# A change to a kernel

A Trainium2 kernel in raw Bass. Each change is traced through the code before it is run; then its result is given, and at the end why.

## The inputs

From the reference program:

~~~python
kernel_name = 'mk_conv_preact_d4_conv_nhwc192_9daa61'
~~~

The reference program's inputs, by name, type and shape:

~~~text
x: float32 [8, 56, 56, 192]
L0_conv_p_w: float32 [576, 192]
L0_conv_p_b: float32 [576]
L0_conv_q_w: float32 [576, 192]
L0_conv_q_b: float32 [576]
L0_conv_v_w: float32 [576, 192]
L0_conv_v_b: float32 [576]
L0_conv_o_w: float32 [192, 576]
L0_conv_o_b: float32 [192]
L0_conv_slope: float32 [1, 576]
L0_conv_t1_w0: float32 [32, 1]
L0_conv_t1_b0: float32 [32]
L0_conv_t1_ws: float32 [3, 32, 32]
L0_conv_t1_bs: float32 [3, 32]
L0_conv_t1_wo: float32 [576, 32]
L0_conv_t1_bo: float32 [576]
L0_conv_t2_w0: float32 [32, 1]
L0_conv_t2_b0: float32 [32]
L0_conv_t2_ws: float32 [3, 32, 32]
L0_conv_t2_bs: float32 [3, 32]
L0_conv_t2_wo: float32 [576, 32]
L0_conv_t2_bo: float32 [576]
L1_conv_p_w: float32 [576, 192]
L1_conv_p_b: float32 [576]
L1_conv_q_w: float32 [576, 192]
L1_conv_q_b: float32 [576]
L1_conv_v_w: float32 [576, 192]
L1_conv_v_b: float32 [576]
L1_conv_o_w: float32 [192, 576]
L1_conv_o_b: float32 [192]
L1_conv_slope: float32 [1, 576]
L1_conv_t1_w0: float32 [32, 1]
L1_conv_t1_b0: float32 [32]
L1_conv_t1_ws: float32 [3, 32, 32]
L1_conv_t1_bs: float32 [3, 32]
L1_conv_t1_wo: float32 [576, 32]
L1_conv_t1_bo: float32 [576]
L1_conv_t2_w0: float32 [32, 1]
L1_conv_t2_b0: float32 [32]
L1_conv_t2_ws: float32 [3, 32, 32]
L1_conv_t2_bs: float32 [3, 32]
L1_conv_t2_wo: float32 [576, 32]
L1_conv_t2_bo: float32 [576]
L2_conv_in_proj_w: float32 [192, 384]
L2_conv_conv_w: float32 [192, 1, 3, 3]
L2_conv_conv_b: float32 [192]
L2_conv_x_proj_w: float32 [4, 192, 44]
L2_conv_dt_w: float32 [4, 12, 192]
L2_conv_dt_b: float32 [4, 192]
L2_conv_A_logs: float32 [4, 192, 16]
L2_conv_Ds: float32 [4, 192]
L2_conv_ln_g: float32 [192]
L2_conv_ln_b: float32 [192]
L2_conv_out_w: float32 [192, 192]
L3_conv_kernel: float32 [7, 12, 16, 16]
~~~

## The kernel

This version passes the check below. Parts that the changes do not touch are left out, as marked.

~~~python
from contextlib import ExitStack
import concourse.bass as bass
from concourse import mybir
F32 = mybir.dt.float32
F32R = mybir.dt.float32r
BF16 = mybir.dt.bfloat16
ALU = mybir.AluOpType
ACT = mybir.ActivationFunctionType
BATCH, SIDE, CH = 8, 56, 192
TOK = SIDE * SIDE
HALF = CH // 2
D1 = 3 * CH
GROUPS = D1 // HALF
CHUNK = 8 * SIDE
NCHUNK = TOK // CHUNK
LAGS = 2 * SIDE
GN_EPS = 1e-5
BANK = 512
# ... lines 19 to 22 left out
class Pool:
# ... lines 24 to 27 left out
    def ps(self, name, shape, dt=F32):
        return self.ctx.enter_context(self.nc.psum_tensor(f"{self.tag}.{name}", shape, dt))
    def sem(self, name):
        return self.sems.enter_context(self.nc.semaphore(f"{self.tag}.{name}"))
# ... lines 32 to 36 left out
def toeplitz_taps(nc, sems, tag, mlp, slope, rpe, consts, taps_dram):
    m = Pool(nc, sems, tag)
    with m.ctx:
# ... lines 40 to 49 left out
        ph = m.ps("ph", [32, 2, BANK])
        pa = m.ps("pa", [HALF, 2, BANK])
# ... lines 52 to 107 left out
        def _(dve):
# ... lines 109 to 111 left out
            dve.tensor_scalar(sl[:], sl[:], 1.0 - 0.95, 0.95, ALU.mult, ALU.add).then_inc(clipped, 1)
            dve.wait_ge(decayed, GROUPS)
            for k in range(2):
                for g in range(GROUPS):
                    n = GROUPS * k + g
                    dve.wait_ge(tap_ready, n + 1)
                    dve.scalar_tensor_tensor(out=taps[:, k, g, :], in0=pa[:, n % 2, 0:LAGS], scalar=bo[:, k, g:g + 1],
                                             in1=decay[:, g, :], op0=ALU.add, op1=ALU.mult).then_inc(tap_done, 1)
def tno_layer(nc, sems, tag, x_in, x_out, weights, out_w, out_b, tables, consts, taps=None, later=None):
    m = Pool(nc, sems, tag)
    with m.ctx:
        x_res = m.sb("x_res", [HALF, 2, 2, TOK])
        xt = m.sb("xt", [128, XTILES, TOK], F32R)
        p_all = m.sb("p_all", [HALF, TOK])
        qv = m.sb("qv", [HALF, TOK])
# ... lines 127 to 150 left out
        p_proj = m.ps("p_proj", [128, 2, BANK])
        p_turn = m.ps("p_turn", [128, 4, BANK])
        p_back, p_toe = p_turn[:, 0:2, :], p_turn[:, 2:4, :]
        p_out = m.ps("p_out", [128, 2, BANK])
# ... lines 155 to 192 left out
        def copy_turned(copy, n):
            k = 4 * (n % HTURNS)
            squares = p_turn[0:SIDE, n % 4, 0:4 * HALF].rearrange("p (e c) -> p e c", e=4)
            return copy((xw if n < HTURNS else xh)[:, :, k:k + 4].rearrange("p c e -> p e c"), squares)
        def copy_toeplitz(copy, n):
            return copy(xw[:, 8 * n:8 * n + 8, :],
                        p_toe[0:SIDE, n % 2, 0:CHUNK].rearrange("p (c h) -> p c h", c=8))
        def steady(eng):
            eng.sem_inc(passed, 1)
        block = m.ctx.enter_context(nc.Block())
        @block.sync
        def _(sp):
            sp.sem_inc(x_stored, 16)
# ... lines 206 to 228 left out
        def _(pool):
# ... lines 230 to 232 left out
            def add_bias(b):
                pool.wait_ge(scaled, b * (2 * len(PIECES)) + 2 * len(PIECES))
                steady(pool)
                for j in range(2):
                    image = x_res[:, bass.ds(b % 2, 1), j, :].rearrange("p a n -> p (a n)")
                    pool.tensor_tensor(image, image, ob[:, j:j + 1].to_broadcast([HALF, TOK]), ALU.add)\
                        .then_inc(biased, 1)
            def make_tables(gs):
                for g in gs:
# ... lines 242 to 244 left out
                    pool.sem_inc(tables_made, 1)
# ... lines 246 to 262 left out
        def _(pe):
            pe.wait_ge(const_in, 48)
            pe.wait_ge(gap_zero, 2)
            pe.sem_inc(toe_ready, 1)
            pe.sem_inc(out_ready, 1)
# ... lines 268 to 353 left out
        def _(act):
            act.sem_inc(silu_done, 1)
            act.wait_ge(gap_zero, 2)
            with act.Fori(0, BATCH) as b:
# ... lines 358 to 367 left out
                with act.Fori(0, GROUPS) as g:
# ... lines 369 to 387 left out
                    for n in range(0, TURNS, 2):
                        act.wait_ge(turn_ready, turn0 + (n + 1))
                        copy_turned(act.copy, n).then_inc(turned[0], 1)
                    for t in P_TURNED:
                        silu_p(t)
                    for n in range(0, TOES, 2):
                        act.wait_ge(toe_ready, toe0 + (n + 1))
                        copy_toeplitz(act.copy, n).then_inc(toe_done[0], 1)
# ... lines 396 to 398 left out
        def _(dve):
            dve.sem_inc(po_done, 1)
            dve.sem_inc(added, 1)
# ... lines 402 to 415 left out
            with dve.Fori(0, BATCH) as b:
# ... lines 417 to 433 left out
                own(dve.tensor_tensor(m2[:], mv[:, :, 0], mv[:, :, 0], ALU.mult))
# ... lines 435 to 437 left out
                own(dve.tensor_tensor(m2[:], gs[:, 0:4:2], gs[:, 0:4:2], ALU.mult))
# ... lines 439 to 442 left out
                own(dve.scalar_tensor_tensor(out=shift[:], in0=gs[:, 0:4:2], scalar=-1.0, in1=rstd[:],
                                             op0=ALU.mult, op1=ALU.mult))
# ... lines 445 to 460 left out
                with dve.Fori(0, GROUPS) as g:
# ... lines 462 to 466 left out
                    for t in range(NCHUNK):
                        dve.wait_ge(silu_done, silu0 + (2 * t + 2))
                        dve.tensor_tensor(qv[:, t * CHUNK:(t + 1) * CHUNK], sq[:, t % 2, :], sv[:, t % 2, :],
                                          ALU.mult).then_inc(qv_done, 1)
# ... lines 471 to 476 left out
                    def times_p(t):
# ... lines 478 to 480 left out
                        dve.tensor_tensor(po[:, t % 2, :], p_back[0:HALF, t % 2, 0:CHUNK],
                                          p_all[:, t * CHUNK:(t + 1) * CHUNK], ALU.mult).then_inc(po_done, 1)
# ... lines 483 to 496 left out
def conv_layer(nc, sems, tag, x_in, x_out, taps_w, consts):
    m = Pool(nc, sems, tag)
    PADDED = SIDE + 2
    with m.ctx:
        x_res = m.sb("x_res", [HALF, 2, 2, TOK])
        xt = m.sb("xt", [128, 2, XTILES, PADDED, PADDED], F32R)
        whole = m.sb("whole", [128, TOK])
# ... lines 504 to 514 left out
        p_stat = m.ps("p_stat", [128, BANK])
        p_conv = m.ps("p_conv", [128, 4, BANK])
# ... lines 517 to 533 left out
        def steady(eng):
            eng.sem_inc(passed, 1)
# ... lines 536 to 539 left out
        def _(sp):
            sp.sem_inc(x_stored, 16)
# ... lines 542 to 563 left out
        def _(pe):
            pe.wait_ge(const_in, 16)
            pe.sem_inc(conv_ready, 1)
# ... lines 567 to 611 left out
        def _(dve):
            dve.sem_inc(added, 1)
            def stats(b):
# ... lines 615 to 630 left out
                own(dve.tensor_tensor(m2[:], mv[:, :, 0], mv[:, :, 0], ALU.mult))
# ... lines 632 to 634 left out
                own(dve.tensor_tensor(m2[:], gs[:, 0:4:2], gs[:, 0:4:2], ALU.mult))
# ... lines 636 to 639 left out
                dve.scalar_tensor_tensor(out=shift[:], in0=gs[:, 0:4:2], scalar=-1.0, in1=rstd[:],
                                         op0=ALU.mult, op1=ALU.mult).then_inc(step, 1)
# ... lines 642 to 688 left out
            add(BATCH - 1, range(OUTS))
PAIRS = 4
STATES, DIRS, RANK = 16, 4, 12
LN_EPS = 1e-5
SPAN = 784
HSPAN = SPAN // 2
RING = 4
NSPAN = TOK // SPAN
PADDED = SIDE + 2
MIX = [[(0, 0), (1, 2)], [(0, 1), (2, 2)], [(3, 0), (4, 1), (5, 2)]]
V_CONV, V_CB, V_G, V_B, V_D, V_DT, V_A, V_END = 0, 9, 10, 11, 12, 16, 20, 84
def scan_layer(nc, sems, tag, x_in, x_out, ap, z_dram, consts):
    m = Pool(nc, sems, tag)
    with m.ctx:
        U_SIZE = 16128
        u = m.sb("u", [128, U_SIZE])
        def view(at, *shape, dt=F32):
            n = 1
            for s in shape:
                n *= s
            words = n if dt is F32 else n // 2
            assert at + words <= U_SIZE
            v = u[:, at:at + words]
            if dt is not F32:
                v = v.bitcast(dt)
            if len(shape) == 2:
                return v.rearrange("p (a b) -> p a b", a=shape[0])
            if len(shape) == 3:
                return v.rearrange("p (a b c) -> p a b c", a=shape[0], b=shape[1])
            return v
        xn = view(0, 3, TOK)
        pad = view(3 * TOK, PADDED, PADDED)
        sel_f = u[0:96, 0:3 * STATES * 128].rearrange("p (a b c) -> p a b c", a=3, b=STATES)
        zs = view(U_SIZE - 2 * CHUNK, 2, CHUNK)
        f = view(0, TOK)
        rest = view(TOK, TOK)
        part = [view(2 * TOK + i * TOK // 2, TOK, dt=BF16) for i in range(3)]
        one_e = view(7 * TOK // 2, TOK)
        t_ln = view(9 * TOK // 2, 2, 2 * CHUNK)
        db = view(TOK, RING, SPAN)
# ... lines 729 to 735 stand in the diff
        zc, xr, oc = (view((15 + 6 * i) * CHUNK, 6, CHUNK) for i in range(3))
        xc = m.sb("xc", [128, 3, TOK])
        y = m.sb("y", [128, 3, TOK])
        d = m.sb("d", [128, TOK])
        du = m.sb("du", [128, TOK])
        bs = m.sb("bs", [96, TOK], BF16)
        cs = m.sb("cs", [96, TOK], BF16)
        sel = m.sb("sel", [96, 3, STATES, 128], BF16)
        ln1 = m.sb("ln1", [128, 1])
        state = m.sb("state", [128, STATES])
        vec = m.sb("vec", [128, 3, V_END])
        dsum = m.sb("dsum", [128, 3])
        dtb = m.sb("dtb", [128, 3 * DIRS])
        nega = m.sb("nega", [128, 3 * DIRS * STATES])
        ident = m.sb("ident", [128, 128])
        w_ssm, w_z, w_gn, w_ln, w_out = (m.sb(n, [128, 6, 128]) for n in ("w_ssm", "w_z", "w_gn", "w_ln", "w_out"))
        w_x = m.sb("w_x", [128, 3, 128])
        w_spread = m.sb("w_spread", [128, 3, 128])
        w_dt = m.sb("w_dt", [128, 128])
        bn = m.sb("bn", [128, 3, NCHUNK, 6])
        mv = m.sb("mv", [128, 3, 2])
        m2 = m.sb("m2", [128, 3])
        gs = m.sb("gs", [128, 6])
        gv = m.sb("gv", [128, 3])
        rstd = m.sb("rstd", [128, 3])
        shift = m.sb("shift", [128, 3])
        ps = m.ps("ps", [128, 8, BANK])
        passed = m.sem("passed")
        const_in = m.sem("const_in")
        exp_made = m.sem("exp_made")
        made2 = m.sem("made2")
        made = m.sem("made")
        x_loaded = m.sem("x_loaded")
        step = m.sem("step")
        gn_ready = m.sem("gn_ready")
        rstd_done = m.sem("rstd_done")
        normed = m.sem("normed")
        mix_ready = m.sem("mix_ready")
        mix_out = m.sem("mix_out")
        z_stored = [m.sem(f"z_stored{i}") for i in range(2)]
        bordered = m.sem("bordered")
        tap_done = m.sem("tap_done")
        xc_done = m.sem("xc_done")
        y_init = m.sem("y_init")
        wx_in = m.sem("wx_in")
        wdt_in = m.sem("wdt_in")
        f_ready = m.sem("f_ready")
        f_out = m.sem("f_out")
        split = m.sem("split")
        gathered = m.sem("gathered")
        dt_ready = m.sem("dt_ready")
        sp_done = m.sem("sp_done")
# ... lines 788 to 794 stand in the diff
        scanned = m.sem("scanned")
        kept = m.sem("kept")
        hc_done = m.sem("hc_done")
        y_ready = m.sem("y_ready")
        y_added = m.sem("y_added")
        fin_in = m.sem("fin_in")
        mean_ready = m.sem("mean_ready")
        var_ready = m.sem("var_ready")
        inv_ready = m.sem("inv_ready")
        share_ready = m.sem("share_ready")
        dev_done = m.sem("dev_done")
        inv_step = m.sem("inv_step")
        gate_step = m.sem("gate_step")
        squared = m.sem("squared")
        rooted = m.sem("rooted")
        out_done = m.sem("out_done")
        x_stored = [m.sem(f"x_stored{i}") for i in range(2)]
        MIXES = 6 * NCHUNK
        ZUSES = (11, 10)
        OUSES = (4, 3)
        STEPS, TAPS9, SPLITS, GATES = 10, 9, 8, 5
        GATHER = 12 * 16
        TILE_N = NSPAN * STATES
        CONSTS = 9
        DPIECES = [(lo, min(lo + 2, NCHUNK)) for lo in range(0, NCHUNK, 2)]
        ND = len(DPIECES)
        assert SPAN <= 2 * CHUNK
        def steady(eng):
            eng.sem_inc(passed, 1)
        def image_view(flat, k):
            return flat.rearrange("p (h w) -> p h w", w=SIDE) if k < 2 else flat.rearrange("p (h w) -> p w h", w=SIDE)
        def scan_view(flat, k):
            g = image_view(flat, k)
            return g[:, ::-1, ::-1] if k % 2 else g
        def tile(t, i):
            return t[:, bass.ds(i, 1), :].rearrange("p a n -> p (a n)")
        def image_parts(dram, pr, place, lo=0, n=TOK):
            for e in range(2):
                row = dram[bass.ds(2 * pr + e, 1), :, lo:lo + n]
                yield place(e), row[:, 0:128, :].rearrange("a p n -> (a p) n")
                yield place(2)[64 * e:64 * e + 64, :], row[:, 128:CH, :].rearrange("a p n -> (a p) n")
        block = m.ctx.enter_context(nc.Block())
        @block.sync
        def _(sp):
            for place, src in ((sel_f, ap["c_sel"]), (ident[:], consts["ident"]), (vec[:], ap["L2_vec"]),
                               (w_ssm[:], ap["L2_ssm"]), (w_z[:], ap["L2_z"]), (w_gn[:], ap["c_mixgn"]),
                               (w_ln[:], ap["c_mixln"]), (w_out[:], ap["L2_out"]), (w_spread[:], ap["c_spread"])):
                sp.dma_start(place, src).then_inc(const_in, 16)
            sp.wait_ge(made, 1)
            with sp.Fori(0, PAIRS) as pr:
                sp.wait_ge(out_done, pr * NCHUNK + 1)
                for s in range(2):
                    sp.wait_ge(x_stored[s], pr * (64 * OUSES[s]) + 64)
                for place, src in image_parts(x_in, pr, lambda i: xn[:, i, :]):
                    sp.dma_start(place, src).then_inc(x_loaded, 16)
                for n in range(3 * NCHUNK):
                    i, t = n // NCHUNK, n % NCHUNK
                    sp.wait_ge(mix_out, pr * MIXES + (2 * NCHUNK * i + NCHUNK + t + 2))
                    sp.dma_start(z_dram[bass.ds(pr, 1), :, i, t * CHUNK:(t + 1) * CHUNK]
                                 .rearrange("a p n -> (a p) n"), zs[:, n % 2, :]).then_inc(z_stored[n % 2], 16)
                for k in range(DIRS):
                    it = sp.snap(pr * DIRS + k)
                    sp.wait_ge(dt_ready, it * (3 * NCHUNK) + 1)
                    sp.dma_start(w_x[:], ap["L2_x"][k]).then_inc(wx_in, 16)
                    def load_dt(i):
                        sp.wait_ge(dt_ready, it * (3 * NCHUNK) + i * NCHUNK + 1)
                        sp.dma_start(w_dt[:], ap["L2_dt"][k][bass.ds(i, 1), :, :].rearrange("a p n -> (a p) n"))\
                          .then_inc(wdt_in, 16)
                    load_dt(0)
                    sp.wait_ge(split, it * SPLITS + SPLITS)
                    sp.wait_ge(y_ready, it * (3 * TILE_N) + RING)
                    for dst, row in ((bs, 32), (cs, 48)):
                        for e in range(2):
                            for i in range(3):
                                at = 48 * e + 16 * i
                                sp.dma_start(dst[at:at + 16, :],
                                             part[i][64 * e + row:64 * e + row + 16, :]).then_inc(gathered, 16)
# ... lines 872 to 877 stand in the diff
                    s = t % 2
                    sp.dma_start(zc[:, 3 * s:3 * s + 3, :],
                                 z_dram[bass.ds(pr, 1), :, :, t * CHUNK:(t + 1) * CHUNK]
                                 .rearrange("a p i n -> (a p) i n")).then_inc(fin_in, 16)
                    for place, src in image_parts(x_in, pr, lambda i: xr[:, 3 * s + i, :], t * CHUNK, CHUNK):
                        sp.dma_start(place, src).then_inc(fin_in, 16)
                load(0)
                for t in range(NCHUNK):
                    s = t % 2
                    if t + 1 < NCHUNK:
                        sp.wait_ge(fin_in, pr * (80 * NCHUNK) + 80 * (t + 1))
                        if t >= 1:
                            sp.wait_ge(out_done, pr * NCHUNK + t + 1)
                        load(t + 1)
                    sp.wait_ge(out_done, pr * NCHUNK + t + 2)
                    for place, dst in image_parts(x_out, pr, lambda i: oc[:, 3 * s + i, :], t * CHUNK, CHUNK):
                        sp.dma_start(dst, place).then_inc(x_stored[s], 16)
            for s in range(2):
                sp.wait_ge(x_stored[s], 64 * OUSES[s] * PAIRS + 64)
# ... lines 897 to 903 stand in the diff
                for s in range(2):
                    pool.wait_ge(x_stored[s], pr * (64 * OUSES[s]) + 64)
                steady(pool)
                pool.memset(pad[:], 0.0).then_inc(bordered, 1)
                with pool.Fori(0, DIRS) as k:
                    it = pool.snap(pr * DIRS + k)
                    split0 = pool.snap(it * SPLITS)
                    for q, (lo, hi) in enumerate(((0, 3), (3, NCHUNK))):
                        span = slice(lo * CHUNK, hi * CHUNK)
                        pool.wait_ge(f_out, it * NCHUNK + hi)
                        steady(pool)
                        pool.tensor_copy(part[0][:, span], f[:, span]).then_inc(split, 1)
                        pool.wait_ge(split, split0 + (4 * q + 1))
                        pool.tensor_tensor(rest[:, span], f[:, span], part[0][:, span], ALU.subtract).then_inc(split, 1)
                        pool.wait_ge(split, split0 + (4 * q + 2))
                        steady(pool)
                        pool.tensor_copy(part[1][:, span], rest[:, span]).then_inc(split, 1)
                        pool.wait_ge(split, split0 + (4 * q + 3))
                        pool.tensor_tensor(part[2][:, span], rest[:, span], part[1][:, span], ALU.subtract)\
                            .then_inc(split, 1)
                    with pool.Fori(0, 3 * NSPAN) as c:
                        n0 = pool.snap((it * (3 * NSPAN) + c) * STATES)
                        for n in range(STATES):
                            r = n % RING
# ... lines 928 to 937 stand in the diff
            pe.sem_inc(y_ready, RING)
            pe.wait_ge(const_in, 16 * CONSTS)
            pe.wait_ge(made, 1)
            def mix(w, src, out_of, i):
                for q, (w_i, s_i) in enumerate(MIX[i]):
                    mm = pe.matmul(out_of, w[:, w_i, :], src(s_i), start=(q == 0), stop=(q == len(MIX[i]) - 1))
                return mm
            with pe.Fori(0, PAIRS) as pr:
                pe.wait_ge(out_done, pr * NCHUNK + 1)
                pe.wait_ge(step, pr * STEPS + 4)
                for i in range(3):
                    mm = mix(w_gn, lambda s: mv[:, s, :], ps[:, 7, 2 * i:2 * i + 2], i)
                mm.then_inc(gn_ready, 1)
                pe.wait_ge(normed, pr * 3 + 3)
                out0 = pe.snap(pr * MIXES)
                for n in range(MIXES):
                    i, q = n // (2 * NCHUNK), n % (2 * NCHUNK)
                    t = q % NCHUNK
                    if n >= 4:
                        pe.wait_ge(mix_out, out0 + (n - 4 + 2))
                    mix(w_ssm if q < NCHUNK else w_z, lambda s: xn[:, s, t * CHUNK:(t + 1) * CHUNK],
                        ps[:, n % 4, 0:CHUNK], i).then_inc(mix_ready, 1)
                for k in range(DIRS):
                    it = pe.snap(pr * DIRS + k)
                    pe.wait_ge(wx_in, it * 16 + 16)
                    pe.wait_ge(xc_done, pr * 3 + 3)
                    for t in range(NCHUNK):
                        if t >= 2:
                            pe.wait_ge(f_out, it * NCHUNK + (t - 1))
                        for i in range(3):
                            mm = pe.matmul(ps[:, t % 2, 0:CHUNK], w_x[:, i, :],
                                           scan_view(xc[:, i, :], k)[:, 8 * t:8 * t + 8, :],
                                           start=(i == 0), stop=(i == 2))
                        mm.then_inc(f_ready, 1)
                    pe.wait_ge(f_out, it * NCHUNK + NCHUNK)
                    steady(pe)
                    with pe.Fori(0, 3) as i:
                        ti = pe.snap(it * 3 + i)
                        sp0 = pe.snap(ti * (4 * ND))
                        pe.wait_ge(wdt_in, ti * 16 + 16)
                        for t in range(NCHUNK):
                            if t >= 4 and t % 2 == 0:
                                pe.wait_ge(sp_done, sp0 + (3 * (t // 2 - 2) + 2))
                            pe.matmul(ps[:, t % 4, 0:CHUNK], w_dt[:], f[:, t * CHUNK:(t + 1) * CHUNK],
                                      start=True, stop=True).then_inc(dt_ready, 1)
                        pe.wait_ge(sp_done, sp0 + 3 * ND)
                        pe.wait_ge(gathered, it * GATHER + GATHER)
                        steady(pe)
                        def spread(rows, c, n, bank):
                            at = (c + n // STATES) * SPAN
                            for h in range(2):
                                mm = pe.matmul(ps[:, bank + h, 0:HSPAN],
                                               sel[:, bass.ds(i, 1), n % STATES, :].rearrange("p a m -> p (a m)"),
                                               rows[:, bass.ds(at + h * HSPAN, HSPAN)], start=True, stop=True)
                            return mm
                        def b_row(c, n, n0):
                            if n >= 2:
                                pe.wait_ge(b_done, n0 + (n - 1))
                                steady(pe)
# ... lines 997 to 1003 stand in the diff
                            n0 = pe.snap((ti * NSPAN + c) * STATES)
                            def share(n):
                                pe.wait_ge(hc_done, n0 + (n + 1 + RING))
                                if n == 0:
                                    pe.wait_ge(y_added, ti * NSPAN + c + 1)
                                for h in range(2):
                                    mm = pe.matmul(ps[:, 6 + h, 0:HSPAN], ident[:],
                                                   hc[:, n % RING, h * HSPAN:(h + 1) * HSPAN],
                                                   start=(n == 0), stop=(n == STATES - 1))
                                mm.then_inc(y_ready, 1)
                            for n in range(STATES):
                                if n + 3 < STATES or not last:
                                    b_row(c, n + 3, n0)
                                if n + 2 < STATES or not last:
                                    c_row(c, n + 2, n0)
                                share(n)
                        first = pe.snap(ti * TILE_N)
                        b_row(0, 0, first)
                        c_row(0, 0, first)
                        b_row(0, 1, first)
                        b_row(0, 2, first)
                        c_row(0, 1, first)
                        with pe.Fori(0, NSPAN - 1) as c:
                            sum_span(c, False)
                        sum_span(NSPAN - 1, True)
                pe.wait_ge(y_added, (pr + 1) * (DIRS * 3 * NSPAN) + 1)
                c0 = pe.snap(pr * NCHUNK)
                def moments(t):
                    if t == 1:
                        pe.wait_ge(dev_done, c0 + 1)
                    elif t >= 2:
                        pe.wait_ge(out_done, c0 + t)
                    for i in range(3):
                        mm = mix(w_ln, lambda s: y[:, s, t * CHUNK:(t + 1) * CHUNK], ps[:, i, 0:CHUNK], i)
                    mm.then_inc(mean_ready, 1)
                    pe.wait_ge(squared, c0 + (t + 1))
                    if t >= 1:
                        pe.wait_ge(inv_step, pr * (2 * NCHUNK) + (2 * t - 1))
                    mix(w_ln, lambda s: squ[:, s, :], ps[:, 6, 0:CHUNK], 2).then_inc(var_ready, 1)
                def spread_inv(t):
# ... lines 1044 to 1046 left out
                    for i in range(3):
                        mm = pe.matmul(ps[:, 3 + i, 0:CHUNK], w_spread[:, i, :], rs[:, t % 2, :], start=True, stop=True)
# ... lines 1049 to 1051 left out
                for t in range(NCHUNK):
# ... lines 1053 to 1056 left out
                    for i in range(3):
                        mm = mix(w_out, lambda s: dev[:, 3 * (t % 2) + s, :], ps[:, i, 0:CHUNK], i)
# ... lines 1059 to 1062 left out
        def _(act):
            act.sem_inc(mix_out, 1)
# ... lines 1065 to 1069 left out
            with act.Fori(0, PAIRS) as pr:
# ... lines 1071 to 1076 left out
                for n in range(MIXES):
                    i, q = n // (2 * NCHUNK), n % (2 * NCHUNK)
                    t = q % NCHUNK
                    if q >= NCHUNK:
# ... lines 1081 to 1084 left out
                        act.activation(zs[:, zi % 2, :], ps[:, n % 4, 0:CHUNK], ACT.Silu).then_inc(mix_out, 1)
                    else:
# ... lines 1087 to 1091 left out
                        act.copy(pad[:, 1 + 8 * t:9 + 8 * t, 1:1 + SIDE],
                                 ps[:, n % 4, 0:CHUNK].rearrange("p (h w) -> p h w", w=SIDE)).then_inc(mix_out, 1)
                silu_xc(2)
                for k in range(DIRS):
                    it = act.snap(pr * DIRS + k)
                    for t in range(NCHUNK):
                        act.wait_ge(f_ready, it * NCHUNK + (t + 1))
                        act.copy(f[:, t * CHUNK:(t + 1) * CHUNK], ps[:, t % 2, 0:CHUNK]).then_inc(f_out, 1)
                    with act.Fori(0, 3) as i:
                        ti = act.snap(it * 3 + i)
                        sp0 = act.snap(ti * (4 * ND))
                        dt0 = act.snap(ti * NCHUNK + 1)
                        d0 = act.snap(ti * (5 * ND))
                        bias = dtb[:, bass.ds(i * DIRS + k, 1)]
                        for h in range(2):
                            act.wait_ge(z_stored[h], (pr + 1) * (16 * ZUSES[h]))
                        steady(act)
                        for q, (lo, hi) in enumerate(DPIECES):
                            x = ps[:, lo % 4:lo % 4 + hi - lo, 0:CHUNK]
                            d_q, e_q = (v[:, lo * CHUNK:hi * CHUNK].rearrange("p (a n) -> p a n", a=hi - lo)
                                        for v in (d, du))
                            act.wait_ge(dt_ready, dt0 + hi)
                            steady(act)
                            act.activation(e_q, x, ACT.Abs, bias=bias).then_inc(sp_done, 1)
                            act.activation(d_q, x, ACT.Relu, bias=bias).then_inc(sp_done, 1)
                            act.wait_ge(sp_done, sp0 + (3 * q + 1))
                            act.activation(e_q, e_q, ACT.Exp, scale=-1.0).then_inc(sp_done, 1)
                        for q, (lo, hi) in enumerate(DPIECES):
                            act.wait_ge(d_step, d0 + (3 * q + 1))
                            if q >= 2:
                                act.wait_ge(d_step, d0 + (3 * ND + max(2 * (q - 2), 1)))
                            act.activation(t_ln[:, q % 2, 0:(hi - lo) * CHUNK], one_e[:, lo * CHUNK:hi * CHUNK], ACT.Ln)\
                               .then_inc(sp_done, 1)
                        def decay(c, n, n0):
                            act.wait_ge(scanned, n0 + (n + 3))
                            steady(act)
                            act.activation(da[:, n % 2, :], d[:, bass.ds((c + n // STATES) * SPAN, SPAN)], ACT.Exp,
                                           scale=nega[:, bass.ds(i * (DIRS * STATES) + (k * STATES + n % STATES), 1)])\
                               .then_inc(a_ready, 1)
                        def decay_span(c, last):
                            n0 = act.snap((ti * NSPAN + c) * STATES)
# ... lines 1133 to 1142 stand in the diff
                        act.wait_ge(d_step, d0 + 5 * ND)
                        for c in range(NSPAN):
                            decay_span(c, c == NSPAN - 1)
                c0 = act.snap(pr * NCHUNK)
                for t in range(NCHUNK):
                    part_of = slice(3 * (t % 2), 3 * (t % 2) + 3)
                    act.wait_ge(dev_done, c0 + (t + 1))
                    if t >= 1:
                        act.wait_ge(var_ready, c0 + t)
                    act.activation(squ[:], dev[:, part_of, :], ACT.Square).then_inc(squared, 1)
                    act.wait_ge(inv_step, pr * (2 * NCHUNK) + (2 * t + 2))
                    act.activation(rs[:, t % 2, :], rs[:, t % 2, :], ACT.Sqrt).then_inc(rooted, 1)
        @block.vector
# ... lines 1156 to 1161 stand in the diff
            dve.sem_inc(x_stored[1], 64)
            dve.wait_ge(const_in, 16 * CONSTS)
            dve.memset(ln1[:], 1.0).then_inc(made2, 1)
            dve.tensor_copy(sel[:], sel_f).then_inc(made2, 1)
            dve.tensor_tensor(dsum[:], vec[:, :, V_D], vec[:, :, V_D + 1], ALU.add).then_inc(made2, 1)
            for q in (2, 3):
                dve.wait_ge(made2, q + 1)
                dve.tensor_tensor(dsum[:], dsum[:], vec[:, :, V_D + q], ALU.add).then_inc(made2, 1)
            dve.tensor_tensor(dtb[:].rearrange("p (i k) -> p i k", i=3), vec[:, :, V_DT:V_A],
                              vec[:, :, V_DT:V_A], ALU.add).then_inc(made2, 1)
            dve.wait_ge(exp_made, 2)
            dve.tensor_scalar(nega[:].rearrange("p (i n) -> p i n", i=3), vec[:, :, V_A:V_END], -1.0, None,
                              ALU.mult).then_inc(made2, 1)
            dve.wait_ge(made2, 7)
            dve.sem_inc(made, 1)
            with dve.Fori(0, PAIRS) as pr:
                done = [0]
                step0 = dve.snap(pr * STEPS)
                def own(ins):
                    done[0] += 1
                    ins.then_inc(step, 1)
                    dve.wait_ge(step, step0 + done[0])
                dve.wait_ge(x_loaded, pr * 64 + 64)
                for i in range(3):
                    for t in range(NCHUNK):
                        ins = dve.bn_stats(bn[:, i, t, :], xn[:, i, t * CHUNK:(t + 1) * CHUNK])
                own(ins)
                steady(dve)
                for i in range(3):
                    ins = dve.bn_aggr(mv[:, i, :], bn[:, i, :, :].rearrange("p t s -> p (t s)"))
                own(ins)
                own(dve.tensor_tensor(m2[:], mv[:, :, 0], mv[:, :, 0], ALU.mult))
                own(dve.tensor_tensor(mv[:, :, 1], mv[:, :, 1], m2[:], ALU.add))
                dve.wait_ge(gn_ready, pr + 1)
                own(dve.tensor_copy(gs[:], ps[:, 7, 0:6]))
                own(dve.tensor_tensor(m2[:], gs[:, 0:6:2], gs[:, 0:6:2], ALU.mult))
                own(dve.tensor_tensor(gv[:], gs[:, 1:6:2], m2[:], ALU.subtract))
                own(dve.tensor_scalar(gv[:], gv[:], GN_EPS, None, ALU.add))
                own(dve.reciprocal(gv[:], gv[:]))
                dve.wait_ge(rstd_done, pr + 1)
                own(dve.scalar_tensor_tensor(out=shift[:], in0=gs[:, 0:6:2], scalar=-1.0, in1=rstd[:],
                                             op0=ALU.mult, op1=ALU.mult))
                assert done[0] == STEPS
                for i in range(3):
                    dve.tensor_scalar(xn[:, i, :], xn[:, i, :], rstd[:, i:i + 1], shift[:, i:i + 1],
                                      ALU.mult, ALU.add).then_inc(normed, 1)
                tap0 = dve.snap(pr * (3 * TAPS9) + 1)
                for i in range(3):
                    dve.wait_ge(mix_out, pr * MIXES + (2 * NCHUNK * i + NCHUNK + 1))
                    acc = xc[:, i, :].rearrange("p (h w) -> p h w", w=SIDE)
                    for q in range(TAPS9):
                        src = pad[:, q // 3:q // 3 + SIDE, q % 3:q % 3 + SIDE]
                        w = vec[:, i, V_CONV + q:V_CONV + q + 1]
                        if q == 0:
                            dve.tensor_scalar(acc, src, w, vec[:, i, V_CB:V_CB + 1], ALU.mult, ALU.add)\
                               .then_inc(tap_done, 1)
                        else:
                            dve.wait_ge(tap_done, tap0 + (TAPS9 * i + q))
                            dve.scalar_tensor_tensor(out=acc, in0=src, scalar=w, in1=acc, op0=ALU.mult,
                                                     op1=ALU.add).then_inc(tap_done, 1)
                for i in range(3):
                    dve.wait_ge(xc_done, pr * 3 + (i + 1))
                    dve.tensor_scalar(y[:, i, :], xc[:, i, :], dsum[:, i:i + 1], None, ALU.mult).then_inc(y_init, 1)
                for k in range(DIRS):
                    it = dve.snap(pr * DIRS + k)
                    dve.wait_ge(y_init, pr * 3 + 3)
                    steady(dve)
                    with dve.Fori(0, 3) as i:
# ... lines 1230 to 1242 left out
                        def times_u(q):
                            dve.wait_ge(d_step, d0 + (3 * ND + max(2 * q, 1)))
                            lo, hi = DPIECES[q]
                            span = slice(lo * CHUNK, hi * CHUNK)
                            du_q, d_q = (v[:, span].rearrange("p (a b) -> p a b", b=SIDE) for v in (du, d))
                            rows = slice(8 * lo, 8 * hi)
                            if k % 2:
                                du_q, d_q, rows = du_q[:, ::-1, ::-1], d_q[:, ::-1, ::-1], slice(SIDE - 8 * hi, SIDE - 8 * lo)
                            dve.tensor_tensor(du_q, d_q, u_k[:, rows, :], ALU.mult).then_inc(d_step, 1)
                        for q, (lo, hi) in enumerate(DPIECES):
                            span = slice(lo * CHUNK, hi * CHUNK)
                            dve.wait_ge(sp_done, sp0 + (3 * ND + q + 1))
                            if q == 0:
                                dve.wait_ge(d_step, d0 + 3 * ND)
                            dve.scalar_tensor_tensor(out=d[:, span], in0=t_ln[:, q % 2, 0:(hi - lo) * CHUNK], scalar=ln1[:],
                                                     in1=d[:, span], op0=ALU.subtract, op1=ALU.add)\
                               .then_inc(d_step, 1)
                            if q >= 1:
                                times_u(q - 1)
                        times_u(ND - 1)
                        dve.wait_ge(d_step, d0 + 5 * ND)
                        dve.wait_ge(kept, ti * TILE_N + STATES)
                        steady(dve)
                        dve.memset(state[:], 0.0).then_inc(zeroed, 1)
                        dve.wait_ge(zeroed, ti + 1)
                        steady(dve)
                        def times_b(c, n, n0):
                            dve.wait_ge(b_ready, n0 + (n + 1))
                            dve.wait_ge(scanned, n0 + (n + 1))
                            b = 2 * (n % 2)
                            dve.tensor_tensor(db[:, n % RING, :].rearrange("p (a n) -> p a n", a=2),
                                              ps[:, b:b + 2, 0:HSPAN],
                                              du[:, bass.ds((c + n // STATES) * SPAN, SPAN)]
                                              .rearrange("p (a n) -> p a n", a=2), ALU.mult).then_inc(b_done, 1)
                        def add_y(c):
                            dve.wait_ge(y_ready, ti * TILE_N + (c * STATES + (STATES + RING)))
                            rows = SPAN // SIDE
                            total = ps[:, 6:8, 0:HSPAN].rearrange("p a (r w) -> p a r w", w=SIDE)
                            row = c * rows
                            if k % 2:
                                total, row = total[:, ::-1, ::-1, ::-1], c * -rows + (SIDE - rows)
# ... lines 1284 to 1289 stand in the diff
                                if n + 1 < STATES or not last:
# ... lines 1291 to 1300 stand in the diff
                        scan_span(0, True, False)
                        with dve.Fori(1, NSPAN - 1) as c:
                            scan_span(c, False, False)
                        scan_span(NSPAN - 1, False, True)
                        add_y(NSPAN - 1)
                dve.wait_ge(y_added, (pr + 1) * (DIRS * 3 * NSPAN) + 1)
                c0 = dve.snap(pr * NCHUNK)
                inv0 = dve.snap(pr * (2 * NCHUNK))
                gate0 = dve.snap(pr * (GATES * NCHUNK))
                def half(t):
                    return slice(3 * (t % 2), 3 * (t % 2) + 3)
                def deviate(t):
                    dve.wait_ge(mean_ready, c0 + (t + 1))
                    dve.tensor_tensor(dev[:, half(t), :], y[:, :, t * CHUNK:(t + 1) * CHUNK], ps[:, 0:3, 0:CHUNK],
                                      ALU.subtract).then_inc(dev_done, 1)
                def invert(t):
                    dve.wait_ge(var_ready, c0 + (t + 1))
                    dve.tensor_scalar(rs[:, t % 2, :], ps[:, 6, 0:CHUNK], LN_EPS, None, ALU.add)\
                       .then_inc(inv_step, 1)
                    dve.wait_ge(inv_step, inv0 + (2 * t + 1))
                    dve.reciprocal(rs[:, t % 2, :], rs[:, t % 2, :]).then_inc(inv_step, 1)
                deviate(0)
                invert(0)
                for t in range(NCHUNK):
                    dv = dev[:, half(t), :]
                    dve.wait_ge(inv_ready, c0 + (t + 1))
                    dve.tensor_tensor(dv, dv, ps[:, 3:6, 0:CHUNK], ALU.mult).then_inc(gate_step, 1)
                    if t + 1 < NCHUNK:
                        deviate(t + 1)
                    dve.wait_ge(gate_step, gate0 + (GATES * t + 1))
                    for i in range(3):
                        dve.tensor_scalar(dv[:, i, :], dv[:, i, :], vec[:, i, V_G:V_G + 1], vec[:, i, V_B:V_B + 1],
                                          ALU.mult, ALU.add).then_inc(gate_step, 1)
                    dve.wait_ge(gate_step, gate0 + (GATES * t + 4))
                    dve.wait_ge(fin_in, pr * (80 * NCHUNK) + 80 * (t + 1))
                    dve.tensor_tensor(dv, dv, zc[:, half(t), :], ALU.mult).then_inc(gate_step, 1)
                    if t + 1 < NCHUNK:
                        invert(t + 1)
                    dve.wait_ge(share_ready, c0 + (t + 1))
                    dve.wait_ge(x_stored[t % 2], pr * (64 * OUSES[t % 2]) + (64 * (t // 2) + 64))
                    dve.tensor_tensor(oc[:, half(t), :], xr[:, half(t), :], ps[:, 0:3, 0:CHUNK],
                                      ALU.add).then_inc(out_done, 1)
def host_layout(arrays):
    import numpy as np
    f = {k: np.asarray(v) for k, v in arrays.items()}
    out = {"x": np.ascontiguousarray(f["x"].reshape(8, TOK, CH).transpose(0, 2, 1))}
# ... lines 1347 to 1374 left out
    mult = (k[:, None] + sign[:, None] * k[None, :]) % 6 + 6 * (s[:, None] ^ s[None, :])
    ke = np.zeros((3, 3, 12, 16, 12, 16), np.float32)
    kern = f["L3_conv_kernel"]
    for g in range(12):
        for t in range(7):
            yy, xx = (1, 1) if t == 0 else nei[act[g, t - 1]]
            for h in range(12):
                ke[yy, xx, mult[g, h], :, g, :] = kern[t, h]
# ... lines 1383 to 1404 left out
    out["L2_vec"] = np.ascontiguousarray(tiled(np.concatenate(
        [a("conv_w").reshape(CH, 9), a("conv_b")[:, None], a("ln_g")[:, None], a("ln_b")[:, None], a("Ds").T,
         a("dt_b").T, a("A_logs").transpose(1, 0, 2).reshape(CH, DIRS * STATES)], 1)))
    wx = np.zeros((DIRS, 128, 3, 128), np.float32)
    wdt = np.zeros((DIRS, 3, 128, 128), np.float32)
    for k in range(DIRS):
# ... lines 1411 to 1418 left out
    sel = np.zeros((2, 3, STATES, 3, STATES, 128), np.float32)
    for n in range(STATES):
        sel[0, :, n, 0, n, :] = sel[1, :, n, 1, n, :] = 1.0
        sel[0, :, n, 2, n, :64] = sel[1, :, n, 2, n, 64:] = 1.0
    out["c_sel"] = sel.reshape(96, 3, STATES, 128)
# ... lines 1424 to 1430 left out
def network(nc, ap, out):
    consts = {k: ap[f"c_{k}"] for k in ("pos", "expo", "ident", "gmean")}
    x1, x2, x3 = (nc.dram_tensor(n, (BATCH, CH, TOK), F32).ap() for n in ("x1", "x2", "x3"))
    z = nc.dram_tensor("z", (PAIRS, 128, 3, TOK), F32).ap()
# ... lines 1435 to 1443 left out
        scan_layer(nc, sems, "L2", x2, x3, ap, z, consts)
        conv_layer(nc, sems, "L3", x3, out, ap["L3_w"], consts)
def kernel(**inputs):
# ... lines 1447 to 1452 left out
    out = nc.dram_tensor("out", (BATCH, CH, TOK), F32, kind="ExternalOutput").ap()
    network(nc, ap, out)
    r = run_bass_kernel_spmd(nc, [arrays], core_ids=[0])
    y = np.asarray(r.results[0]["out"]).reshape(BATCH, CH, TOK)
    return np.ascontiguousarray(y.transpose(0, 2, 1)).reshape(BATCH, SIDE, SIDE, CH)
~~~

## The check

Each version is built for the chip and then run in the instruction-level simulator with its race detector on. The run must end, and the outputs must be finite and agree with the reference within bounds. A version can fail by a data race, a semaphore race, a deadlock, NaN or inf, wrong values, a read of memory that it has not written, or a refusal by the build. The simulator fills memory that was never written with NaN and refuses most reads of bytes that still belong to an earlier tile.

## Change 1, to the kernel above

~~~diff
--- before.py
+++ after.py
@@ -729,7 +729,6 @@
         hs = view(TOK + RING * SPAN, RING, SPAN)
         hc = view(TOK + 2 * RING * SPAN, RING, SPAN)
         da = view(TOK + 3 * RING * SPAN, 2, SPAN)
-        cb = view(TOK + (3 * RING + 2) * SPAN, 2, SPAN)
         dev = view(0, 6, CHUNK)
         squ = view(6 * CHUNK, 3, CHUNK)
         rs = view(9 * CHUNK, 2, CHUNK)
@@ -788,7 +787,6 @@
         d_step = m.sem("d_step")
         b_ready = m.sem("b_ready")
         c_ready = m.sem("c_ready")
-        c_out = m.sem("c_out")
         a_ready = m.sem("a_ready")
         b_done = m.sem("b_done")
         zeroed = m.sem("zeroed")
@@ -872,6 +870,7 @@
                     with sp.Fori(1, 3) as i:
                         load_dt(i)
                 sp.wait_ge(y_added, pr * (DIRS * 3 * NSPAN) + DIRS * 3 * NSPAN + 1)
+                sp.wait_ge(kept, pr * (DIRS * 3 * TILE_N) + (DIRS * 3 * TILE_N + STATES))
                 for s in range(2):
                     sp.wait_ge(z_stored[s], pr * (16 * ZUSES[s]) + 16 * ZUSES[s])
                 def load(t):
@@ -897,7 +896,6 @@
         @block.gpsimd
         def _(pool):
             pool.sem_inc(kept, STATES)
-            pool.sem_inc(hc_done, RING)
             pool.wait_ge(made, 1)
             with pool.Fori(0, PAIRS) as pr:
                 pool.wait_ge(out_done, pr * NCHUNK + 1)
@@ -928,10 +926,6 @@
                             pool.wait_ge(scanned, n0 + (n + 1 + RING))
                             steady(pool)
                             pool.tensor_copy(state[:, n:n + 1], hs[:, r, SPAN - 1:SPAN]).then_inc(kept, 1)
-                            pool.wait_ge(c_out, n0 + (n + 1))
-                            pool.wait_ge(y_ready, n0 + (n + 1))
-                            pool.tensor_tensor(hc[:, r, :], hs[:, r, :], cb[:, n % 2, :], ALU.mult)\
-                                .then_inc(hc_done, 1)
         @block.tensor
         def _(pe):
             pe.sem_inc(dt_ready, 1)
@@ -997,7 +991,7 @@
                             spread(bs, c, n, 2 * (n % 2)).then_inc(b_ready, 1)
                         def c_row(c, n, n0):
                             if n >= 1:
-                                pe.wait_ge(c_out, n0 + n)
+                                pe.wait_ge(hc_done, n0 + (n + RING))
                                 steady(pe)
                             spread(cs, c, n, 4).then_inc(c_ready, 1)
                         def sum_span(c, last):
@@ -1133,10 +1127,6 @@
                             for n in range(STATES):
                                 if n + 1 < STATES or not last:
                                     decay(c, n + 1, n0)
-                                act.wait_ge(c_ready, n0 + (n + 1))
-                                act.wait_ge(hc_done, n0 + (n + 3))
-                                act.copy(cb[:, n % 2, :].rearrange("p (a n) -> p a n", a=2),
-                                         ps[:, 4:6, 0:HSPAN]).then_inc(c_out, 1)
                         act.wait_ge(d_step, d0 + (3 * ND + 1))
                         act.wait_ge(sp_done, sp0 + 4 * ND)
                         decay(0, 0, act.snap(ti * (NSPAN * STATES)))
@@ -1156,6 +1146,7 @@
         def _(dve):
             dve.sem_inc(tap_done, 1)
             dve.sem_inc(scanned, RING)
+            dve.sem_inc(hc_done, RING)
             dve.sem_inc(y_added, 1)
             dve.sem_inc(out_done, 1)
             dve.sem_inc(x_stored[0], 64)
@@ -1284,6 +1275,13 @@
                             place = image_view(tile(y, i), k)[:, bass.ds(row, rows), :]\
                                 .rearrange("p (a r) w -> p a r w", a=2)
                             dve.tensor_tensor(place, place, total, ALU.add).then_inc(y_added, 1)
+                        def times_c(n, n0):
+                            dve.wait_ge(scanned, n0 + (n + 1 + RING))
+                            dve.wait_ge(c_ready, n0 + (n + 1))
+                            dve.wait_ge(y_ready, n0 + (n + 1))
+                            dve.tensor_tensor(hc[:, n % RING, :].rearrange("p (a n) -> p a n", a=2),
+                                              hs[:, n % RING, :].rearrange("p (a n) -> p a n", a=2),
+                                              ps[:, 4:6, 0:HSPAN], ALU.mult).then_inc(hc_done, 1)
                         def scan_span(c, first, last):
                             n0 = dve.snap((ti * NSPAN + c) * STATES)
                             for n in range(STATES):
@@ -1291,10 +1289,10 @@
                                     times_b(c, n + 1, n0)
                                 dve.wait_ge(a_ready, n0 + (n + 1))
                                 dve.wait_ge(b_done, n0 + (n + 1))
-                                dve.wait_ge(kept, n0 + (n + 1))
-                                dve.wait_ge(hc_done, n0 + (n + 1))
+                                dve.wait_ge(kept, n0 + (n + 1 + STATES - RING))
                                 dve.tensor_tensor_scan(hs[:, n % RING, :], da[:, n % 2, :], db[:, n % RING, :],
                                                        state[:, n:n + 1], ALU.mult, ALU.add).then_inc(scanned, 1)
+                                times_c(n, n0)
                                 if n == 1 and not first:
                                     add_y(c - 1)
                         times_b(0, 0, dve.snap(ti * TILE_N))
~~~

### Trace

**Step 1. The diff, hunk by hunk.**
- `cb` goes (u words 14112..15680).
- `c_out` goes.
- sync gains a `kept` wait before the final loads.
- gpsimd no longer seeds `hc_done`.
- gpsimd loses the `hc` product with its waits on `c_out` and `y_ready`.
- `c_row` waits `hc_done >= n0 + (n + RING)` instead of `c_out >= n0 + n`.
- ACT loses the copy of ps banks 4, 5 with its waits on `c_ready` and `hc_done`.
- DVE seeds `hc_done` with 4.
- DVE gains `times_c`: `hs` times ps banks 4, 5 into `hc`.
- The scan's `kept` wait rises from n0+n+1 to n0+n+13, its `hc_done` wait goes, and `times_c(n, n0)` follows each scan.

**Step 2. Operands.** SPAN = 784, HSPAN = 392, NSPAN = 4, TILE_N = 64. In `times_c`, out and in0 are (128, 2, 392) fp32 views in SBUF, and in1 is `ps[:, 4:6, 0:HSPAN]`. VectorE may take one PSUM tensor input, as the Trainium skill states, and there is exactly one. `times_b` has the same form. Printed uses of `cb` and `c_out` are all removed.

**Step 3. RAW on hs.** Let g = n0 + n. `scanned` is seeded with 4, so `scanned >= g + 5` means scans 0..g have completed. `times_c(g)` carries that wait even on its own engine, which the skill requires for a same-engine read after write. Covered at g = 0 (5), g = 17 (22) and the last.

**Step 4. The c banks.** There is one bank pair, 4 and 5. `c_row(m)` waits `hc_done >= m + 4`, meaning products 0..m-1 finished. For m = 1 the value is 5, product 0. For local n = 16 or 17 the same n0 is used, giving products 15 and 16. `c_row(0, 0, first)` has no wait: is the previous tile's last product finished? The previous `share(15)` waited `hc_done` for it, on the same PE queue. ACT no longer touches these banks, and PE writes to 0-3 and 6-7 are other banks.

**Step 5. hc slots.** `times_c(g)` waits `y_ready >= g + 1`. With seed 4 that means g-3 shares completed, so share g-4, the reader of slot g%4, is done. At g = 3 the seed satisfies 4; at g = 4 share 0 is needed. The reader `share(g)` waits `hc_done >= g + 5`, product g.

**Step 6. hs slot reuse without the hc_done wait.** Scan g overwrites slot g%4, read by keep g-4 and product g-4. `kept >= g + 13` with seed 16 means g-3 keeps, so keep g-4 is done. At g = 0 the value 13 is met by the seed; at g = 4, 17 needs keep 0. Is product g-4 known to be complete? `times_c(g-1)`, before scan g, waits `c_ready >= g`; `c_row(g-1)` waited for product g-2. That closes it inside a tile; at a tile start, the last `add_y` waited for all shares and hence all products.

**Step 7. state.** Scan g needs keep g-16 of the previous span; the new wait implies keep g-4, which is stronger. Keep g writes `state[n]` after `scanned >= g + 5`. The tile-start memset still waits `kept >= ti*64 + 16`.

**Step 8. Deadlock at a span border.** PE at n = 15 does `b_row(18)`, `c_row(17)`, `share(15)`.
- `b_row(18)` needs `times_b(16)`, issued by DVE at n = 15.
- `c_row(17)` needs product 16, DVE's n = 0 of the next span. That needs `c_row(16)` (PE n = 14) and `y_ready >= 17`, share 12. Both come earlier.
- Then `share(15)` issues. DVE at n = 1 needs `b_row(18)`, `c_row(17)` and share 13, then `add_y` needs share 15. All precede PE's next block.
- PE's next span does `b_row(3)` and `c_row(2)`, needing product 1, which stands before `add_y`; then `share(0)` waits for `add_y`.

No cycle. On the first trip `c_row(2)` needs product 1, which needs `c_row(1)`, already issued in the prologue. In the last span the rows stop at 15, and `share(14)` and `share(15)` wait only for products. Decay m needs scan m-2; no cycle there either.

**Step 9. Removed ACT waits.** Could ACT run ahead into `d`, `du` or `t_ln`? `decay` keeps `scanned >= n0 + (n + 3)`, scan m-2, for the two `da` slots. The next tile's Abs and Relu need `dt_ready`, produced by PE after the last share, hence after the DVE products and every earlier `times_b`. `t_ln` (14112..15904) now overlaps no scan buffer.

**Step 10. Overlays at the end of a pair.** `hs` is 6272..9408 and `zc` is 6720..9408, so loads could overwrite `hs` while gpsimd reads its last columns. The added sync wait is pr*768 + 784; after pair pr `kept` is 16 + 768*(pr+1), equal. Later `xn` loads follow on sync. `xr` and `oc` start at 9408, over `hc` and `da`; `y_added` implies that the shares, products and scans are done.

**Step 11. Overlays at the next direction.** `part[0]` and `part[1]` (6272..9408) cover `hs`; `part[2]` covers hc slots 0 and 1. Pool writes them after `f_out`. DVE's products precede the last shares, then PE's `f_ready` matmuls, then ACT, then `f_out`: ordered. The last keeps read the last column of each `hs` slot on Pool; Pool's first `part[0]` copy (words 6272..6943) touches none of these, and the `part` copies that reach them come after Pool's own waits on `split`. Formerly the `hc` product and its `hc_done` chain lay between. Is it a race? It is write after read. The skill says ordinary compute gives each Q7 core its own 16 partitions, starting N+1 when its share of N is finished; both operations use matching partitions, so on the chip a core's read comes first. Its warning concerns another core's partitions. The gathers read parts written after that, through `split`.
`one_e`'s writer stands in omitted lines; from the view it lies over hc slots 2, 3 and `da`, and the last `add_y` has waited for all shares.

**Step 12. Semaphores.** `hc_done` now rises only from DVE, seed included; `kept` only from Pool. Counts per tile stay 64. Nothing clears them in the printed lines.

**Step 13. Weighing.** Values are the same fp32 product, with the copy left out. The riskiest new access is the direct DVE read of banks 4 and 5, closed by `pe.wait_ge(hc_done, n0 + (n + RING))`; the residual doubt is Pool's same-engine write after read at the direction change. The forecast is that the version passes.

Verdict before the run: it passes the check (chance of passing: 81 in 100).

### Result

The version passed the check. It also gave the right result on a Trainium2 chip.

## Why change 1 passed

A near version failed with a data race:

~~~text
RaceCondition: Single-core race (core 0)
WRITE(L2.u) without proper synchronization with prior op READ(L2.u) which is Pool instruction #875, but this WRITE is only synchronized with Pool instructions through #874. The current op is SDMA packets on HWDGE queue of SP (qSPDynamicHW) engines 0,1,2,3,4,5,6,7,8,9,10,11,12,13,14,15 (#528 on engine 0).
Prior Instruction I-4379 :  PL TensorCopy out=[dt.float32@L2.state_set+12:[[16, 128], [1, 1]]] in=[dt.float32@L2.u_set+7055:[[16128, 128], [1, 1]]]  update:S[L2.kept]++1
[cut]
~~~

From that version to this one:

~~~diff
--- before.py
+++ after.py
@@ -871,4 +871,5 @@
                         load_dt(i)
                 sp.wait_ge(y_added, pr * (DIRS * 3 * NSPAN) + DIRS * 3 * NSPAN + 1)
+                sp.wait_ge(kept, pr * (DIRS * 3 * TILE_N) + (DIRS * 3 * TILE_N + STATES))
                 for s in range(2):
                     sp.wait_ge(z_stored[s], pr * (16 * ZUSES[s]) + 16 * ZUSES[s])
~~~

The easiest place to break was the reuse of `u` at the end of a pair. Before the change, Pool issued each `kept` copy and then the `hc` product. PE's `share` waited `hc_done`, and the sync engine's `y_added` wait therefore covered the copies too. With the product on DVE, `y_added` no longer covers the last copies. The last scan, local n = 15, waits only `kept >= n0 + 28`, seed 16 included, so copies n = 12 to 15 of the last span stay open.

The near version's message names such a pair. Pool's TensorCopy into `state` column 12 reads `u` word 7055 = 6272 + 783, the last column of `hs` slot 0. The racing write is an SP-queue DMA; likely it is `load(0)` into `zc`, words 6720 to 8063. The message says Pool is covered only through #874, while the read is #875.

The only differing line, `sp.wait_ge(kept, ...)`, asks for 768·pr + 784. That equals the seed 16 plus 768 copies per pair, so every copy has finished and the wait can be met. The rule comes from the code and the message: a wait on DVE's result orders nothing that Pool does outside that chain.

On PSUM banks 4 and 5, `pe.wait_ge(hc_done, n0 + (n + RING))` holds back each overwrite by `c_row` except a tile's first, `c_row(0, 0, first)`; that one has no wait of its own, and within a pair stands on PE's queue behind the previous tile's `share(15)`, which waited for the last product.

The trace in hindsight. The forecast was right. Step 10 decided it: it names the hazard and matches 784 + 768·pr to the count. One phrase there is false: "`xr` and `oc` start at 9408". `xr` starts at 9408, but `oc` starts at 27·448 = 12096; the conclusion about `hc` and `da` stands. Step 11 leaves the `one_e` writer to omitted lines. Its doubt about the last copies against Pool's own `part` copy drew no race report, and the chip run gave the right result: the `part` copies that reach the words these copies read come after Pool's own waits on `split`, which later Pool instructions raise.

To carry over. When a product moves to another engine and a small copy stays behind, check each reuse of the copy's source bytes: where a wait covered the copy only through the product, the reuse needs another wait or an explicit drain that covers the copy, here a wait on the copy's own semaphore, with seed and total recounted.
